# Order of loads and stores in the sync engine's queue for the expert blocks

A Trainium2 kernel in raw Bass, reviewed for correctness before it was run.

## The reference

~~~python
import numpy as np
import jax
import jax.numpy as jnp
def _softmax(x, axis=-1):
    return jax.nn.softmax(x, axis=axis)
def _gelu(x):
    return jax.nn.gelu(x, approximate=True)
def _silu(x):
    return jax.nn.silu(x)
def _sigmoid(x):
    return jax.nn.sigmoid(x)
def _layernorm(x, axis=-1, eps=1e-05):
    m = jnp.mean(x, axis=axis, keepdims=True)
    v = jnp.var(x, axis=axis, keepdims=True)
    return (x - m) / jnp.sqrt(v + eps)
def _scatter_add(tgt, idx, src, axis=0):
    return tgt.at[idx].add(src)
def _segment_sum(src, seg, n):
    return jax.ops.segment_sum(src, seg, n)
kernel_name = 'mk_flamingo_gated_d2_seqx_r8_35eef1'
def setup_inputs(seed: int=0):
    np.random.seed(seed)
    _w = jnp.asarray
    def _rec_inputs():
        import jax
        import jax.numpy as jnp
        _rk = jax.random.key(seed)
        x = 7.22e-05 + 1 * jax.random.normal(jax.random.fold_in(_rk, 1), (128, 64, 128), jnp.float32)
        _lenS = 64 - jax.random.randint(jax.random.fold_in(_rk, 7), (128,), 0, max(1, 64 // 4) + 1, jnp.int32)
        _lenS2 = 64 - jax.random.randint(jax.random.fold_in(_rk, 8), (128,), 0, max(1, 64 // 4) + 1, jnp.int32)
        _ctx_1024P = jax.random.normal(jax.random.fold_in(_rk, 11), (128, 16, 128), jnp.float32)
        _ctx_1024c = jax.random.dirichlet(jax.random.fold_in(_rk, 511), 0.3 * jnp.ones((16,), jnp.float32), (128, 64))
        _ctx_1024t = jnp.einsum('bsk,bkd->bsd', _ctx_1024c, _ctx_1024P)
        _ctx_1024t = _ctx_1024t * jax.lax.rsqrt(jnp.mean(jnp.square(_ctx_1024t)) + 1e-12) * 0.953939
        ctx_1024 = 4.13588e-05 + 0.999923 * (_ctx_1024t + 0.3 * jax.random.normal(jax.random.fold_in(_rk, 611), (128, 64, 128), jnp.float32))
        _g = jax.random.normal(jax.random.fold_in(_rk, 9001), (2, 2), jnp.float32)
        _g = jnp.sign(_g) * jnp.maximum(jnp.abs(_g), 1.0) + (_g == 0) * 1.0
        g_xattn = _g[0]
        g_ffn = _g[1]
        return (x, ctx_1024, g_xattn, g_ffn)
    x, ctx_1024, g_xattn, g_ffn = _rec_inputs()
    def _L0_xattn_setup():
        import jax, jax.numpy as jnp
        import numpy as np
        DIM = 128
        NHEADS = 16
        HEAD_DIM = DIM // NHEADS
        def _split_heads(x):
            B, S, _ = x.shape
            return x.reshape(B, S, NHEADS, HEAD_DIM).transpose(0, 2, 1, 3)
        key = jax.random.key(seed)
        ks = jax.random.split(key, 11)
        B, S = (4, 256)
        scale = 1.0 / np.sqrt(DIM)
        inp = {'Q': jax.random.normal(ks[0], (B, S, DIM), jnp.float32), 'K': jax.random.normal(ks[1], (B, S, DIM), jnp.float32), 'V': jax.random.normal(ks[2], (B, S, DIM), jnp.float32), 'Wq': jax.random.normal(ks[3], (DIM, DIM), jnp.float32) * scale, 'bq': jnp.zeros((DIM,), jnp.float32), 'Wk': jax.random.normal(ks[4], (DIM, DIM), jnp.float32) * scale, 'bk': jnp.zeros((DIM,), jnp.float32), 'Wv': jax.random.normal(ks[5], (DIM, DIM), jnp.float32) * scale, 'bv': jnp.zeros((DIM,), jnp.float32), 'Wo': jax.random.normal(ks[6], (DIM, DIM), jnp.float32) * scale, 'bo': jnp.zeros((DIM,), jnp.float32)}
        return inp
    _L0_xattn_all = _L0_xattn_setup()
    _L0_xattn_in = {k: v for k, v in _L0_xattn_all.items() if k in ('Wq', 'bq', 'Wk', 'bk', 'Wv', 'bv', 'Wo', 'bo')}
    del _L0_xattn_all
    def _L0_ffn_setup():
        import math
        import jax, jax.numpy as jnp
        import numpy as np
        E = 8
        TOPK = 2
        CF = 1.25
        EPS = 1e-05
        NEG = -1e+30
        def _layer_norm(x, gamma, beta):
            mu = jnp.mean(x, axis=-1, keepdims=True)
            var = jnp.mean((x - mu) ** 2, axis=-1, keepdims=True)
            return (x - mu) * jax.lax.rsqrt(var + EPS) * gamma + beta
        key = jax.random.key(seed)
        ks = jax.random.split(key, 8)
        B, S, H, F = (4, 256, 128, 512)
        hidden_states = jax.random.normal(ks[0], (B, S, H), jnp.float32)
        token_mask = jnp.ones((B, S), jnp.int32)
        Wr = jax.random.normal(ks[1], (H, E), jnp.float32) * 0.001
        br = jnp.zeros((E,), jnp.float32)
        W1 = jax.random.normal(ks[2], (E, H, F), jnp.float32) * (1.0 / np.sqrt(H))
        b1 = jax.random.normal(ks[3], (E, F), jnp.float32) * 0.01
        W2 = jax.random.normal(ks[4], (E, F, H), jnp.float32) * (1.0 / np.sqrt(F))
        b2 = jax.random.normal(ks[5], (E, H), jnp.float32) * 0.01
        gamma = jnp.ones((H,), jnp.float32)
        beta = jnp.zeros((H,), jnp.float32)
        return {'hidden_states': hidden_states, 'Wr': Wr, 'br': br, 'W1': W1, 'b1': b1, 'W2': W2, 'b2': b2, 'gamma': gamma, 'beta': beta, 'token_mask': token_mask}
    _L0_ffn_all = _L0_ffn_setup()
    _L0_ffn_in = {k: v for k, v in _L0_ffn_all.items() if k in ('Wr', 'br', 'W1', 'b1', 'W2', 'b2', 'gamma', 'beta', 'token_mask')}
    del _L0_ffn_all
    def _L1_xattn_setup():
        import jax, jax.numpy as jnp
        import numpy as np
        D_MODEL = 128
        N_HEADS = 16
        SPARSITY_FACTOR = 4
        HEAD_DIM = D_MODEL // N_HEADS
        SCALE = HEAD_DIM ** (-0.5)
        def _band_mask(seq_len: int, stride: int) -> jnp.ndarray:
            i = jnp.arange(seq_len)[:, None]
            j = jnp.arange(seq_len)[None, :]
            return jnp.abs(i - j) <= stride
        key = jax.random.key(seed)
        kq, kk, kv = jax.random.split(key, 3)
        B, S = (32, 128)
        q = jax.random.normal(kq, (B, S, D_MODEL), dtype=jnp.float32)
        k = jax.random.normal(kk, (B, S, D_MODEL), dtype=jnp.float32)
        v = jax.random.normal(kv, (B, S, D_MODEL), dtype=jnp.float32)
        return {'q': q, 'k': k, 'v': v}
    _L1_xattn_all = _L1_xattn_setup()
    _L1_xattn_in = {k: v for k, v in _L1_xattn_all.items() if k in ()}
    del _L1_xattn_all
    def _L1_ffn_setup():
        import jax, jax.numpy as jnp
        import numpy as np
        import math
        HID, HD, E, MIN_E = (128, 128, 16, 2)
        B, T = (4, 256)
        IS_CAUSAL = True
        def _l2norm(x, axis):
            return x / jnp.sqrt(jnp.sum(x * x, axis=axis, keepdims=True) + 1e-12)
        def _gating(hidden_states, sim_matrix, gates):
            b, t, c = hidden_states.shape
            flat = hidden_states.reshape(b * t, c)
            logits = _l2norm(flat, -1) @ _l2norm(sim_matrix, 0) - jax.nn.sigmoid(gates)
            gated = jax.nn.relu(logits)
            mask = (gated > 0).astype(gated.dtype)
            inactive = jnp.sum(mask, axis=1) == 0
            _, top_idx = jax.lax.top_k(logits, MIN_E)
            fb = jnp.sum(jax.nn.one_hot(top_idx, E, dtype=mask.dtype), axis=1)
            mask = mask + inactive[:, None].astype(mask.dtype) * fb
            masked = jnp.where(mask > 0, gated, -jnp.inf)
            probs = jax.nn.softmax(masked, axis=-1)
            return probs
        key = jax.random.key(seed)
        ks = jax.random.split(key, 6)
        a_qkv = math.sqrt(6.0 / (HID + HD))
        a_o = math.sqrt(6.0 / (HD + HID))
        return {'hidden_states': jax.random.normal(ks[0], (B, T, HID), jnp.float32), 'sim_matrix': jax.random.normal(ks[1], (HID, E), jnp.float32), 'gates': jnp.zeros((E,), jnp.float32), 'q_proj': jax.random.uniform(ks[2], (E, HID, HD), jnp.float32, -a_qkv, a_qkv), 'k_proj': jax.random.uniform(ks[3], (E, HID, HD), jnp.float32, -a_qkv, a_qkv), 'v_proj': jax.random.uniform(ks[4], (E, HID, HD), jnp.float32, -a_qkv, a_qkv), 'o_proj': jax.random.uniform(ks[5], (E, HD, HID), jnp.float32, -a_o, a_o)}
    _L1_ffn_all = _L1_ffn_setup()
    _L1_ffn_in = {k: v for k, v in _L1_ffn_all.items() if k in ('sim_matrix', 'gates', 'q_proj', 'k_proj', 'v_proj', 'o_proj')}
    del _L1_ffn_all
    return {'x': x, 'ctx_1024': ctx_1024, 'g_xattn': g_xattn, 'g_ffn': g_ffn, 'L0_xattn_Wq': _L0_xattn_in['Wq'], 'L0_xattn_bq': _L0_xattn_in['bq'], 'L0_xattn_Wk': _L0_xattn_in['Wk'], 'L0_xattn_bk': _L0_xattn_in['bk'], 'L0_xattn_Wv': _L0_xattn_in['Wv'], 'L0_xattn_bv': _L0_xattn_in['bv'], 'L0_xattn_Wo': _L0_xattn_in['Wo'], 'L0_xattn_bo': _L0_xattn_in['bo'], 'L0_ffn_Wr': _L0_ffn_in['Wr'], 'L0_ffn_br': _L0_ffn_in['br'], 'L0_ffn_W1': _L0_ffn_in['W1'], 'L0_ffn_b1': _L0_ffn_in['b1'], 'L0_ffn_W2': _L0_ffn_in['W2'], 'L0_ffn_b2': _L0_ffn_in['b2'], 'L0_ffn_gamma': _L0_ffn_in['gamma'], 'L0_ffn_beta': _L0_ffn_in['beta'], 'L0_ffn_token_mask': _L0_ffn_in['token_mask'], 'L1_ffn_sim_matrix': _L1_ffn_in['sim_matrix'], 'L1_ffn_gates': _L1_ffn_in['gates'], 'L1_ffn_q_proj': _L1_ffn_in['q_proj'], 'L1_ffn_k_proj': _L1_ffn_in['k_proj'], 'L1_ffn_v_proj': _L1_ffn_in['v_proj'], 'L1_ffn_o_proj': _L1_ffn_in['o_proj']}
def reference(x, ctx_1024, g_xattn, g_ffn, L0_xattn_Wq, L0_xattn_bq, L0_xattn_Wk, L0_xattn_bk, L0_xattn_Wv, L0_xattn_bv, L0_xattn_Wo, L0_xattn_bo, L0_ffn_Wr, L0_ffn_br, L0_ffn_W1, L0_ffn_b1, L0_ffn_W2, L0_ffn_b2, L0_ffn_gamma, L0_ffn_beta, L0_ffn_token_mask, L1_ffn_sim_matrix, L1_ffn_gates, L1_ffn_q_proj, L1_ffn_k_proj, L1_ffn_v_proj, L1_ffn_o_proj):
    import jax
    import jax.numpy as jnp
    def _L0_xattn_ref(Q, K, V, Wq, bq, Wk, bk, Wv, bv, Wo, bo):
        import jax, jax.numpy as jnp
        import numpy as np
        DIM = 128
        NHEADS = 16
        HEAD_DIM = DIM // NHEADS
        def _split_heads(x):
            B, S, _ = x.shape
            return x.reshape(B, S, NHEADS, HEAD_DIM).transpose(0, 2, 1, 3)
        q = _split_heads(Q @ Wq + bq)
        k = _split_heads(K @ Wk + bk)
        v = _split_heads(V @ Wv + bv)
        scores = jnp.einsum('bhqd,bhkd->bhqk', q, k) / np.sqrt(HEAD_DIM)
        attn = jax.nn.softmax(scores, axis=-1)
        out = jnp.einsum('bhqk,bhkd->bhqd', attn, v)
        B, H, S, hd = out.shape
        out = out.transpose(0, 2, 1, 3).reshape(B, S, H * hd)
        return out @ Wo + bo
    def _L0_ffn_ref(hidden_states, Wr, br, W1, b1, W2, b2, gamma, beta, token_mask):
        import math
        import jax, jax.numpy as jnp
        import numpy as np
        E = 8
        TOPK = 2
        CF = 1.25
        EPS = 1e-05
        NEG = -1e+30
        def _layer_norm(x, gamma, beta):
            mu = jnp.mean(x, axis=-1, keepdims=True)
            var = jnp.mean((x - mu) ** 2, axis=-1, keepdims=True)
            return (x - mu) * jax.lax.rsqrt(var + EPS) * gamma + beta
        B, S, H = hidden_states.shape
        x = hidden_states.reshape(-1, H)
        N = x.shape[0]
        logits = x @ Wr + br
        top_vals, top_idx = jax.lax.top_k(logits, TOPK)
        w = jax.nn.softmax(top_vals, axis=-1)
        flat_idx = top_idx.reshape(-1)
        flat_tok = jnp.repeat(jnp.arange(N), TOPK)
        w_flat = w.reshape(-1)
        cap = max(int(math.ceil(N / E * CF)), 1)
        key_mat = jnp.where(flat_idx[None, :] == jnp.arange(E)[:, None], w_flat[None, :], NEG)
        kv, ki = jax.lax.top_k(key_mat, cap)
        valid = kv > NEG / 2
        tok = flat_tok[ki]
        gate = jnp.where(valid, w_flat[ki], 0.0)
        xe = x[tok]
        h1 = jnp.einsum('ech,ehf->ecf', xe, W1) + b1[:, None, :]
        h1 = jax.nn.gelu(h1, approximate=False)
        y = jnp.einsum('ecf,efh->ech', h1, W2) + b2[:, None, :]
        out = jnp.zeros_like(x).at[tok.reshape(-1)].add((y * gate[..., None]).reshape(-1, H))
        out = out.reshape(B, S, H) + hidden_states
        return _layer_norm(out, gamma, beta)
    def _L1_xattn_ref(q, k, v):
        import jax, jax.numpy as jnp
        import numpy as np
        D_MODEL = 128
        N_HEADS = 16
        SPARSITY_FACTOR = 4
        HEAD_DIM = D_MODEL // N_HEADS
        SCALE = HEAD_DIM ** (-0.5)
        def _band_mask(seq_len: int, stride: int) -> jnp.ndarray:
            i = jnp.arange(seq_len)[:, None]
            j = jnp.arange(seq_len)[None, :]
            return jnp.abs(i - j) <= stride
        B, S, _ = q.shape
        qh = q.reshape(B, S, N_HEADS, HEAD_DIM).transpose(0, 2, 1, 3)
        kh = k.reshape(B, S, N_HEADS, HEAD_DIM).transpose(0, 2, 1, 3)
        vh = v.reshape(B, S, N_HEADS, HEAD_DIM).transpose(0, 2, 1, 3)
        scores = jnp.einsum('bhqd,bhkd->bhqk', qh, kh) * SCALE
        mask = _band_mask(S, SPARSITY_FACTOR)
        scores = jnp.where(mask, scores, -jnp.inf)
        weights = jax.nn.softmax(scores, axis=-1)
        out = jnp.einsum('bhqk,bhkd->bhqd', weights, vh)
        return out.transpose(0, 2, 1, 3).reshape(B, S, D_MODEL)
    def _L1_ffn_ref(hidden_states, sim_matrix, gates, q_proj, k_proj, v_proj, o_proj):
        import jax, jax.numpy as jnp
        import numpy as np
        import math
        HID, HD, E, MIN_E = (128, 128, 16, 2)
        B, T = (4, 256)
        IS_CAUSAL = True
        def _l2norm(x, axis):
            return x / jnp.sqrt(jnp.sum(x * x, axis=axis, keepdims=True) + 1e-12)
        def _gating(hidden_states, sim_matrix, gates):
            b, t, c = hidden_states.shape
            flat = hidden_states.reshape(b * t, c)
            logits = _l2norm(flat, -1) @ _l2norm(sim_matrix, 0) - jax.nn.sigmoid(gates)
            gated = jax.nn.relu(logits)
            mask = (gated > 0).astype(gated.dtype)
            inactive = jnp.sum(mask, axis=1) == 0
            _, top_idx = jax.lax.top_k(logits, MIN_E)
            fb = jnp.sum(jax.nn.one_hot(top_idx, E, dtype=mask.dtype), axis=1)
            mask = mask + inactive[:, None].astype(mask.dtype) * fb
            masked = jnp.where(mask > 0, gated, -jnp.inf)
            probs = jax.nn.softmax(masked, axis=-1)
            return probs
        b, t, c = hidden_states.shape
        rw = _gating(hidden_states, sim_matrix, gates).reshape(b, t, E)
        q = jnp.einsum('btc,ech,bte->bth', hidden_states, q_proj, rw)
        k = jnp.einsum('btc,ech,bte->bth', hidden_states, k_proj, rw)
        v = jnp.einsum('btc,ech,bte->bth', hidden_states, v_proj, rw)
        scale = 1.0 / math.sqrt(HD)
        scores = jnp.einsum('bqh,bkh->bqk', q, k) * scale
        if IS_CAUSAL:
            causal = jnp.tril(jnp.ones((t, t), dtype=bool))
            scores = jnp.where(causal[None], scores, -jnp.inf)
        attn = jax.nn.softmax(scores, axis=-1)
        ao = jnp.einsum('bqk,bkh->bqh', attn, v)
        out = jnp.einsum('bth,ehc,bte->btc', ao, o_proj, rw)
        return out
    x = x + jnp.tanh(g_xattn[0]) * _L0_xattn_ref(_layernorm(x, axis=-1), ctx_1024, ctx_1024, L0_xattn_Wq, L0_xattn_bq, L0_xattn_Wk, L0_xattn_bk, L0_xattn_Wv, L0_xattn_bv, L0_xattn_Wo, L0_xattn_bo)
    x = x + jnp.tanh(g_ffn[0]) * _L0_ffn_ref(_layernorm(x, axis=-1), L0_ffn_Wr, L0_ffn_br, L0_ffn_W1, L0_ffn_b1, L0_ffn_W2, L0_ffn_b2, L0_ffn_gamma, L0_ffn_beta, L0_ffn_token_mask)
    x = x + jnp.tanh(g_xattn[1]) * _L1_xattn_ref(_layernorm(x, axis=-1), ctx_1024, ctx_1024)
    x = x + jnp.tanh(g_ffn[1]) * _L1_ffn_ref(_layernorm(x, axis=-1), L1_ffn_sim_matrix, L1_ffn_gates, L1_ffn_q_proj, L1_ffn_k_proj, L1_ffn_v_proj, L1_ffn_o_proj)
    return x
_drawn_inputs = setup_inputs
def setup_inputs(seed=0):
    import zlib
    import numpy as np
    out = dict(_drawn_inputs(seed))
    spreads = {'g_ffn': (-1.0, 0.2),
     'L0_xattn_bq': (0.0, 0.1),
     'L0_xattn_bk': (0.0, 0.8),
     'L0_xattn_bv': (0.0, 0.1),
     'L0_xattn_bo': (0.0, 0.1),
     'L0_ffn_br': (0.0, 0.1),
     'L0_ffn_gamma': (1.0, 0.2),
     'L0_ffn_beta': (0.0, 0.1),
     'L1_ffn_gates': (0.0, 0.1)}
    factors = {'L0_ffn_b1': 4.62, 'L0_ffn_b2': 3.679}
    for name, (base, spread) in spreads.items():
        noise = np.random.default_rng([zlib.crc32(name.encode()), seed]).standard_normal(out[name].shape)
        drawn = base * np.exp(spread * noise) if base else spread * noise
        out[name] = jnp.asarray(drawn.astype(out[name].dtype))
    for name, factor in factors.items():
        out[name] = (out[name] * factor).astype(out[name].dtype)
    return out
~~~

## The kernel before

This version passed the check below.

Parts that the change does not touch are left out, as marked.

~~~python
from contextlib import ExitStack
import concourse.bass as bass
from concourse import mybir
ALU = mybir.AluOpType
ACT = mybir.ActivationFunctionType
F32 = mybir.dt.float32
BF16 = mybir.dt.bfloat16
I32 = mybir.dt.int32
U32 = mybir.dt.uint32
AX = mybir.AxisListType
P = 128
B, SEQ, DM = 128, 64, 128
N = B * SEQ
T = N // P
NH = 16
HD = DM // NH
SCALE = float(HD) ** -0.5
G = 4
E0, F0 = 8, 512
FB = F0 // P
CAP = 1280
ROWS = E0 * CAP
XT = CAP // 256
BLOCKS = 2 * XT
E1 = 16
EPS = 1e-5
BAND = 4
NEG = -1.0e30
LOWEST = -3.0e38
SATURATED = 16.635532
E_LAG = 3
RING = 8
SKIP = 1 << 20
W1COL = HD + 1
C = 2
def build(nc, x, ctx_in, g_xattn, g_ffn, Wq, bq, Wk, bk, Wv, bv, Wo, bo, Wr, br, W1, b1, W2, b2,
          gamma, beta, token_mask, sim_matrix, gates, q_proj, k_proj, v_proj, o_proj, out):
    with ExitStack() as stack:
        def sb(name, shape, dt=F32):
            return stack.enter_context(nc.sbuf_tensor(name, shape, dt))
        def sem(name):
            return stack.enter_context(nc.semaphore(name))
# ... lines 43 to 46 left out
        routed = nc.dram_tensor("routed_rows", [ROWS, DM], F32, kind="Internal").ap()
        expert_out = nc.dram_tensor("expert_rows", [ROWS, DM], F32, kind="Internal").ap()
# ... lines 49 to 184 left out
        prn = sb("prn", [P, P])
        prT = sb("prT", [P, P])
        aoT = sb("aoT", [P, P])
        rwt = sb("rwt", [P, E1])
        z = part(1, E1, DM)
        zsum = sb("zsum", [P, DM])
        result = sb("result", [P, 2, DM])
        psS = stack.enter_context(nc.psum_tensor("psS", [P, G, 512], F32))
        psT = stack.enter_context(nc.psum_tensor("psT", [P, 512], F32))
        psP = stack.enter_context(nc.psum_tensor("psP", [P, 512], F32))
        psR = stack.enter_context(nc.psum_tensor("psR", [P, 512], F32))
        psO = stack.enter_context(nc.psum_tensor("psO", [P, 512], F32))
        o_ps = psO[:, 0:NH * W1COL].rearrange("p (h w) -> p h w", w=W1COL)
        y_ps = psO[:, 272:400]
        zb = (psP, psR, psO)
        lg_ps = psO[:, 400:400 + E1]
        loads = sem("loads")
        made = sem("made")
        consts = sem("consts")
        prep = sem("prep")
        tanhs = sem("tanhs")
        x_in = sem("x_in")
        ctx_s = [sem(f"ctx_s{j}") for j in range(2)]
        variances = sem("variances")
        roots = sem("roots")
        x_norm = sem("x_norm")
        xc_ps = sem("xc_ps")
        xc_sb = sem("xc_sb")
        proj = sem("proj")
        qx_w = sem("qx_w")
        kT_w = sem("kT_w")
        vx_w = sem("vx_w")
        scores = sem("scores")
        shifted = sem("shifted")
        probs = sem("probs")
        pT_ps = sem("pT_ps")
        pT_sb = sem("pT_sb")
        av = sem("av")
        o_norm = sem("o_norm")
        oT_p = sem("oT_p")
        oT_s = sem("oT_s")
        y_p = sem("y_p")
        y_s = sem("y_s")
        h_norm = sem("h_norm")
        h_kept = sem("h_kept")
        hT_p = sem("hT_p")
        hT_s = sem("hT_s")
        lg_p = sem("lg_p")
        lg_s = sem("lg_s")
        top = sem("top")
        top_kept = sem("top_kept")
        out_s = sem("out_s")
        searched = sem("searched")
        counted = sem("counted")
        simprep = sem("simprep")
        gexp_s = sem("gexp_s")
        routes_d = sem("routes_d")
        zeroed = sem("zeroed")
        staged_s = sem("staged_s")
        put = [sem(f"put{j}") for j in range(RING)]
        taken = sem("taken")
        w_in = [sem(f"w_in{j}") for j in range(2)]
        rows_in_s = [sem(f"rows_in_s{j}") for j in range(2)]
        seen = sem("seen")
        rT_ps = sem("rT_ps")
        rT_sb = sem("rT_sb")
        hid_ps = sem("hid_ps")
        hid_sb = sem("hid_sb")
        yrow_ps = sem("yrow_ps")
        yrow_sb = sem("yrow_sb")
        rows_out_s = [sem(f"rows_out_s{j}") for j in range(2)]
        fetch_idx = sem("fetch_idx")
        fetched_s = [sem(f"fetched_s{j}") for j in range(2)]
        merged = sem("merged")
        moe_n = sem("moe_n")
        squares_s = sem("squares_s")
        norm_s = sem("norm_s")
        x2_s = sem("x2_s")
        vdup_s = [sem(f"vdup_s{j}") for j in range(2)]
        g_in = sem("g_in")
        g_ex = sem("g_ex")
        rw_s = sem("rw_s")
        ewts = sem("ewts")
        xs_s = sem("xs_s")
        xsT_p = sem("xsT_p")
        xsT_s = sem("xsT_s")
        qkv_p = sem("qkv_p")
        qkv_s = sem("qkv_s")
        qkT_p = sem("qkT_p")
        qkT_s = sem("qkT_s")
        sc_p = sem("sc_p")
        sc_m = sem("sc_m")
        pr_e = sem("pr_e")
        pr_s = sem("pr_s")
        prT_p = sem("prT_p")
        prT_s = sem("prT_s")
        ao_p = sem("ao_p")
        ao_s = sem("ao_s")
        z_p = sem("z_p")
        z_s = sem("z_s")
        res_s = sem("res_s")
        res_out = [sem(f"res_out{j}") for j in range(2)]
        LOOPED = [*ctx_s, variances, roots, x_norm, xc_ps, xc_sb, proj, qx_w, kT_w, vx_w, scores, shifted, probs, pT_ps,
                  pT_sb, av, o_norm, oT_p, oT_s, y_p, y_s, h_norm, h_kept, hT_p, hT_s, lg_p, lg_s, top, top_kept,
                  searched, counted, staged_s, taken, *w_in, *rows_in_s, rT_ps, rT_sb, hid_ps, hid_sb, yrow_ps,
                  yrow_sb, *rows_out_s, fetch_idx, merged, moe_n, x2_s, squares_s, norm_s, *vdup_s, g_in, g_ex, rw_s, xs_s, xsT_p, xsT_s,
                  qkv_p, qkv_s, qkT_p, qkT_s, sc_p, sc_m, pr_e, pr_s, prT_p, prT_s, ao_p, ao_s, z_p, z_s, res_s,
                  *res_out]
        def number(k, off):
            return off if k is None else k * 2 + off
        def tile(a, k, off):
            if k is None:
                return a[:, off]
            half = a[:, :, :].rearrange("p (k j) d -> p k j d", j=2)
            return half[:, bass.ds(k + off // 2, 1), off % 2, :].rearrange("p o d -> p (o d)")
        def after(engine, semaphore, count):
            if not isinstance(count, int) or count > 0:
                engine.wait_ge(semaphore, count + C)
        def upto(count, total):
            return min(count, total) if isinstance(count, int) else count
        def run_steps(engine, first, last, before, behind, step):
            lo = -before
            hi = T - 1 - behind
            hi -= (hi - lo + 1) % 2
            for s in range(first, lo):
                step(None, s)
            with engine.Fori(0, (hi - lo + 1) // 2) as k:
                for j in range(2):
                    step(k, lo + j)
            for s in range(hi + 1, last + 1):
                step(None, s)
        def bcast(v, n):
            return v.rearrange("(o n) -> o n", o=1).broadcast_to([P, n])
        LOADS = [
            (wq_sb[:, :], Wq), (wk_sb[:, :], Wk), (wv_sb[:, :], Wv), (wo_sb[:, :], Wo), (wr_sb[:, :], Wr),
            (bq_sb[:, :], bq.rearrange("(n o) -> n o", o=1)), (bk_sb[:, :], bk.rearrange("(n o) -> n o", o=1)),
            (bv_sb[:, 0, :], bcast(bv, DM)), (bv_sb[:, 1, :], bcast(bv, DM)), (bo_sb[:, :], bcast(bo, DM)),
            (br_sb[:, :], bcast(br, E0)), (gamma_sb[:, :], bcast(gamma, DM)), (beta_sb[:, :], bcast(beta, DM)),
            (sim_sb[:, :], sim_matrix), (sig[:, :], bcast(gates, E1)),
            (g_sb[:, 0:2], bcast(g_xattn, 2)), (g_sb[:, 2:4], bcast(g_ffn, 2)),
        ]
        block = stack.enter_context(nc.Block())
        @block.sync
        def _(sp):
            for s in LOOPED:
                sp.sem_inc(s, C)
            for dst, src in LOADS:
                sp.dma_start(dst, src).then_inc(loads, 16)
            sp.dma_start(xres[:, 0:4, :], x_d[:, 0:4, :]).then_inc(x_in, 16)
            def load_ctx(k, off):
                i = number(k, off)
                after(sp, xc_ps, i - 1)
                sp.dma_start(ctok[:, off % 2, :], tile(ctx_d, k, off)).then_inc(ctx_s[off % 2], 16)
            for i in range(2):
                load_ctx(None, i)
            sp.wait_ge(x_in, 16)
            sp.dma_start(xres[:, 4:T, :], x_d[:, 4:T, :]).then_inc(x_in, 16)
            with sp.Fori(0, T // 2 - 1) as k:
                for j in range(2):
                    load_ctx(k, 2 + j)
            sp.wait_ge(made, 2)
            for c in range(ROWS // P // 16):
                sp.dma_start(routed.rearrange("(p r) d -> p (r d)", p=P)[:, c * 2048:(c + 1) * 2048], zero1[:, :]).then_inc(zeroed, 16)
            for e3, w in enumerate((q_proj, k_proj, v_proj)):
                sp.dma_start(wqkv[:, :, e3 * DM:(e3 + 1) * DM], w.rearrange("e c h -> c e h")).then_inc(ewts, 16)
            sp.dma_start(wo1[:, :, :], o_proj.rearrange("e h c -> h e c")).then_inc(ewts, 16)
            for s in put:
                sp.wait_ge(s, 32 * T // RING)
            w1_d = W1.rearrange("(k j) c f -> k j c f", j=2)
            w2_d = W2.rearrange("(k j) (f p) c -> k j p f c", j=2, p=P)
            b1_d = b1.rearrange("(k j) (f p) -> k j p f", j=2, p=P)
            b2_d = b2.rearrange("(k j) (o c) -> k j o c", j=2, o=1)
            in_d = routed.rearrange("(k j m r p) d -> k j m p r d", j=2, m=XT, r=2, p=P)
            out_rows_d = expert_out.rearrange("(k j m r p) d -> k j m p r d", j=2, m=XT, r=2, p=P)
            def store_rows(k, t):
                after(sp, yrow_sb, k * BLOCKS + t + 1)
                sp.sem_inc(seen, 1)
                sp.dma_start(out_rows_d[bass.ds(k, 1), t // XT, t % XT].rearrange("o p r d -> (o p) r d"),
                             rows_out[:, t % 2, :, :]).then_inc(rows_out_s[t % 2], 16)
            def load_weights(k, j, done, ahead=0):
                one = bass.ds(k, 1)
                after(sp, yrow_ps, done)
                sp.dma_start(w1_sb[:, j, :], w1_d[ahead:][one, j].rearrange("o c f -> (o c) f")).then_inc(w_in[j], 16)
                sp.dma_start(w2_sb[:, j, :, :], w2_d[ahead:][one, j].rearrange("o p f c -> (o p) f c")).then_inc(w_in[j], 16)
                with nc.allow_non_contiguous_dma(reason="one bias per partition"):
                    sp.dma_start(b1_sb[:, j, :], b1_d[ahead:][one, j].rearrange("o p f -> (o p) f")).then_inc(w_in[j], 16)
                sp.dma_start(b2_sb[:, j, :], b2_d[ahead:][one, j].rearrange("o q c -> (o q) c").broadcast_to([P, DM])).then_inc(w_in[j], 16)
            def load_rows(k, t, ahead=0):
                after(sp, rT_ps, (k * BLOCKS) + (ahead * BLOCKS + t - 1))
                sp.dma_start(rows_in[:, t % 2, :, :], in_d[ahead:][bass.ds(k, 1), t // XT, t % XT].rearrange("o p r d -> (o p) r d")).then_inc(rows_in_s[t % 2], 16)
            def two_experts(k, last):
                for t in range(BLOCKS):
                    if t == 1:
                        load_weights(k, 1, k * BLOCKS)
                    if t == XT + 1 and not last:
                        load_weights(k, 0, k * BLOCKS + XT, ahead=1)
                    if t + 2 < BLOCKS:
                        load_rows(k, t + 2)
                    elif not last:
                        load_rows(k, t + 2 - BLOCKS, ahead=1)
                    store_rows(k, t)
            load_weights(0, 0, 0)
            for t in range(2):
                load_rows(0, t)
            with sp.Fori(0, E0 // 2 - 1) as k:
                two_experts(k, False)
            two_experts(E0 // 2 - 1, True)
            for s in rows_out_s:
                sp.wait_ge(s, 16 * XT * (E0 // 2) + C)
            def load_ctx2(k, off):
                i = number(k, off)
                after(sp, xc_ps, T + i - 1)
                sp.dma_start(ctok[:, off % 2, :], tile(ctx_d, k, off)).then_inc(ctx_s[off % 2], 16)
                after(sp, vx_w, 2 * T + i * 2 - 2)
                half = ctxdup_d.rearrange("s (k j) b d -> s k j b d", j=2)[:, :, off % 2]
                src = half[:, off // 2] if k is None else half[:, bass.ds(k + off // 2, 1)].rearrange("s o b d -> s (o b) d")
                for h in range(2):
                    sp.dma_start(vdup[h * SEQ:(h + 1) * SEQ, off % 2, :, :], src).then_inc(vdup_s[off % 2], 16)
            def step(k, off):
                if k is not None or 0 <= off + 3 < T:
                    load_ctx2(k, off + 3)
                if k is not None or 0 <= off - 5 < T:
                    after(sp, res_s, number(k, off) - 4)
                    sp.dma_start(tile(out_d, k, off - 5), result[:, (off - 5) % 2, :]).then_inc(res_out[(off - 5) % 2], 16)
            run_steps(sp, -3, T + 4, -5, 3, step)
            for s in res_out:
                sp.wait_ge(s, 16 * (T // 2) + C)
        @block.gpsimd
        def _(pool):
            steps = []
            def make(instruction):
                instruction.then_inc(made, 1)
                steps.append(1)
                pool.wait_ge(made, len(steps))
            make(pool.memset(ones[:, :], 1.0))
            make(pool.memset(zero1[:, :], 0.0))
            make(pool.memset(powr[:, :], -0.5))
            make(pool.affine_select(out=ident[:, :], in_=ones[:, :], pattern=[[-1, P]], compare_op=ALU.is_equal,
                                    fill=0.0, base=0, channel_multiplier=1))
            make(pool.affine_select(out=before[:, :], in_=ones[:, :], pattern=[[1, P]], compare_op=ALU.is_gt,
                                    fill=0.0, base=0, channel_multiplier=-1))
            make(pool.affine_select(out=causal[:, :], in_=zero1[:, 0:P], pattern=[[-1, P]], compare_op=ALU.is_ge,
                                    fill=NEG, base=0, channel_multiplier=1))
            make(pool.memset(causal[SEQ:P, 0:SEQ], NEG))
            for h in range(2):
                rows = slice(h * SEQ, (h + 1) * SEQ)
                make(pool.affine_select(out=band[rows, :], in_=zero1[rows, 0:SEQ], pattern=[[-1, SEQ]],
                                        compare_op=ALU.is_ge, fill=NEG, base=BAND, channel_multiplier=1))
                make(pool.affine_select(out=band[rows, :], in_=band[rows, :], pattern=[[1, SEQ]],
                                        compare_op=ALU.is_ge, fill=NEG, base=BAND, channel_multiplier=-1))
            make(pool.iota(iota8[:, :], pattern=[[1, E0]], base=0, channel_multiplier=0,
                           allow_small_or_imprecise_dtypes=True))
            make(pool.iota(iota16[:, :], pattern=[[1, E1]], base=0, channel_multiplier=0,
                           allow_small_or_imprecise_dtypes=True))
            make(pool.iota(caps[:, :], pattern=[[CAP, E0]], base=0, channel_multiplier=0,
                           allow_small_or_imprecise_dtypes=True))
            def step(k, off):
                n = number(k, off)
                after(pool, variances, n + 3)
                pool.tensor_tensor(root[:, 0:2], veps[:, 0:2], powr[:, 0:2], ALU.pow).then_inc(roots, 1)
                if k is not None or 0 <= off - 3 < T:
                    after(pool, top, 2 * n - 4)
                    pool.sem_inc(taken, 1)
                    pool.tensor_copy(tile(topv, k, off - 3), mx8[:, 0:2]).then_inc(top_kept, 1)
                    pool.tensor_copy(tile(topi, k, off - 3), ix8[:, 0:2]).then_inc(top_kept, 1)
                if k is not None or 0 <= off - 2 < T:
                    after(pool, h_norm, n - 1)
                    pool.sem_inc(taken, 1)
                    pool.tensor_copy(tile(hres, k, off - 2), hn[:, :]).then_inc(h_kept, 1)
            run_steps(pool, -2, T + 2, -3, 2, step)
            pool.wait_ge(simprep, 2)
            pool.tensor_tensor(simsq[:, :], simsq[:, :], powr[:, 0:E1], ALU.pow).then_inc(simprep, 1)
            pool.wait_ge(zeroed, 16 * (ROWS // P // 16))
            with pool.Fori(0, T // RING) as k:
                for j in range(RING):
                    pool.wait_ge(staged_s, k * (2 * RING) + 2 * j + 2 + C)
                    pool.sem_inc(taken, 1)
                    for slot in range(2):
                        pool.indirect_dma_start(
                            out=routed, out_offset=bass.IndirectOffsetOnAxis(ap=staged_row[:, j, slot:slot + 1], axis=0),
                            in_=staged[:, j, :], in_offset=None, bounds_check=ROWS - 1, oob_is_err=False).then_inc(put[j], 16)
            for s in rows_out_s:
                pool.wait_ge(s, 16 * XT * (E0 // 2) + C)
            def fetch(k, off):
                i = number(k, off)
                after(pool, merged, i - 1)
                pool.sem_inc(taken, 1)
                pool.tensor_copy(fetch_row[:, off % 2, :], tile(get_row, k, off)).then_inc(fetch_idx, 1)
                after(pool, fetch_idx, i + 1)
                pool.sem_inc(taken, 1)
                for slot in range(2):
                    pool.indirect_dma_start(
                        out=fetched[:, off % 2, slot, :], out_offset=None, in_=expert_out,
                        in_offset=bass.IndirectOffsetOnAxis(ap=fetch_row[:, off % 2, slot:slot + 1], axis=0)).then_inc(fetched_s[off % 2], 16)
            def step(k, off):
                n = number(k, off)
                after(pool, variances, T + 5 + n + 5)
                pool.tensor_tensor(root[:, :], veps[:, :], powr[:, 0:3], ALU.pow).then_inc(roots, 1)
                if k is not None or 0 <= off + 4 < T:
                    xt = tile(xres, k, off + 4)
                    after(pool, moe_n, n + 5)
                    pool.sem_inc(taken, 1)
                    pool.tensor_tensor(moen[:, :], moen[:, :], tggamma[:, :], ALU.mult)
                    pool.tensor_tensor(xt, xt, tgbeta[:, :], ALU.add).then_inc(x2_s, 1)
                    after(pool, x2_s, 2 * n + 9)
                    pool.sem_inc(taken, 1)
                    pool.tensor_tensor(xt, xt, moen[:, :], ALU.add).then_inc(x2_s, 1)
                if k is not None or 0 <= off < T:
                    after(pool, squares_s, n + 1)
                    after(pool, lg_s, T + n)
                    pool.tensor_tensor(norm[:, :], squares[:, :], powr[:, 0:1], ALU.pow).then_inc(norm_s, 1)
                    after(pool, h_norm, T + n + 1)
                    pool.sem_inc(taken, 1)
                    pool.tensor_copy(tile(hres, k, off), hn[:, :]).then_inc(h_kept, 1)
                if k is not None or 0 <= off + 6 < T:
                    fetch(k, off + 6)
            for i in range(2):
                fetch(None, i)
            run_steps(pool, -4, T + 1, -2, 6, step)
        MADE = 14
        @block.vector
        def _(dve):
            dve.wait_ge(made, MADE)
            dve.wait_ge(loads, 16 * len(LOADS))
            dve.tensor_reduce(headmask4[:, :], ident[:, :].rearrange("p (g h d) -> p h g d", g=G, h=4),
                              AX.XY, ALU.add).then_inc(prep, 1)
            dve.wait_ge(prep, 1)
            for b in range(2):
                dve.tensor_copy(headmask[:, b, :, :], headmask4[:, :].unsqueeze(2).broadcast_to([P, 4, SEQ])).then_inc(prep, 1)
            dve.tensor_copy(ident_bf[:, :], ident[:, :]).then_inc(prep, 1)
            dve.tensor_copy(ones_bf[:, :], ones[:, :]).then_inc(prep, 1)
            dve.memset(vx[:, :, :, :, :, :, :], 0.0).then_inc(prep, 1)
            dve.wait_ge(prep, 6)
            for h in range(2):
                dve.memset(vx[h * SEQ:(h + 1) * SEQ, :, :, :, :, h, HD].rearrange("p u b g h -> p (u b g h)"), 1.0).then_inc(prep, 1)
            dve.wait_ge(tanhs, 1)
            dve.tensor_scalar(tgbo[:, :], bo_sb[:, :], tg[:, 0:1], None, ALU.mult).then_inc(prep, 1)
            dve.wait_ge(prep, 9)
            dve.tensor_copy(mx[:, 0:1], tg[:, 0:1]).then_inc(consts, 1)
            dve.memset(mv[:, :, :], 1.0)
            dve.memset(veps[:, :], 1.0)
            dve.drain()
            s4 = psS[:, :, 0:2 * P].rearrange("p g (a k) -> p g a k", k=SEQ)
            def maxima(i):
                after(dve, scores, i + 1)
                dve.tensor_reduce(mx[:, :].rearrange("p (g a) -> p g a", g=G), s4, AX.X, ALU.max)
            def shift_scores(i, buffer):
                after(dve, pT_ps, 2 * i - 2)
                dve.tensor_tensor(es[:, buffer].rearrange("p g b (a k) -> p g (b a) k", k=SEQ), s4,
                                  mx[:, :].rearrange("p (g a) -> p g a", g=G).unsqueeze(3).broadcast_to([P, G, 4, SEQ]),
                                  ALU.subtract).then_inc(shifted, 1)
            def norm_heads():
                dve.reciprocal(rc[:, :], o_ps[:, :, HD])
                dve.drain()
                dve.tensor_tensor(osb[:, :, :], o_ps[:, :, 0:HD], rc[:, :].unsqueeze(2).broadcast_to([P, NH, HD]),
                                  ALU.mult).then_inc(o_norm, 1)
            def step(k, off):
                n = number(k, off)
                def has(lag):
                    return k is not None or 0 <= off + lag < T
                if has(1):
                    after(dve, proj, n + 2)
                    for h in range(2):
                        rows = slice(h * SEQ, (h + 1) * SEQ)
                        v = psP[rows, 2 * P:4 * P].rearrange("p (b g j h d) -> p (b g) j h d", b=2, g=G, j=2, h=2)[:, :, h, :, :]
                        bvv = bv_sb[rows, :, :].rearrange("p b (g j h d) -> p (b g) j h d", g=G, j=2, h=2)[:, :, h, :, :]
                        after(dve, av, n)
                        dst = vx[rows, (off + 1) % 2, :, :, :, h, 0:HD].rearrange("p b g h d -> p (b g) h d")
                        dve.tensor_tensor(dst, v, bvv, ALU.add).then_inc(vx_w, 1)
                if has(-1):
                    after(dve, av, n)
                if has(-2):
                    after(dve, y_p, n - 1)
                if has(-3):
                    after(dve, lg_p, n - 2)
                if has(-1):
                    after(dve, oT_p, n - 1)
                    norm_heads()
                if has(-2):
                    dve.scalar_tensor_tensor(ytmp[:, :], y_ps, tg[:, 0:1], tgbo[:, :], ALU.mult, ALU.add).then_inc(y_s, 1)
                if has(-3):
                    after(dve, top_kept, 2 * n - 6)
                    dve.tensor_tensor(lg[:, :], psO[:, 400:400 + E0], br_sb[:, :], ALU.add).then_inc(lg_s, 1)
                dve.drain()
                if has(-2):
                    x1 = tile(xres, k, off - 2)
                    dve.tensor_tensor(x1, x1, ytmp[:, :], ALU.add)
                if has(2):
                    dve.bn_stats(stats[:, 0, :], tile(xres, k, off + 2))
                if has(-3):
                    dve.max(mx8[:, :], lg[:, :]).then_inc(top, 1)
                dve.drain()
                if has(-2):
                    dve.bn_stats(stats[:, 1, :], x1)
                if has(2):
                    dve.bn_aggr(mv[:, 0, :], stats[:, 0, :])
                if has(-3):
                    dve.max_index(ix8[:, :], mx8[:, :], lg[:, :]).then_inc(top, 1)
                dve.drain()
                if has(-2):
                    dve.bn_aggr(mv[:, 1, :], stats[:, 1, :])
# ... lines 586 to 738 left out
            def add_bias(k, t):
                n = k * BLOCKS + t
                dve.wait_ge(yrow_ps, n + 1 + C)
                dve.wait_ge(rows_out_s[t % 2], k * (16 * XT) + 16 * (t // 2) + C)
                dve.tensor_tensor(rows_out[:, t % 2, :, :], yb[t % 2][:, 0:2 * P].rearrange("p (r d) -> p r d", r=2),
                                  b2_sb[:, t // XT, :].unsqueeze(1).broadcast_to([P, 2, DM]), ALU.add).then_inc(yrow_sb, 1)
            def keep_turned_rows(k, t):
                n = k * BLOCKS + t
                after(dve, rT_ps, n + 1)
                after(dve, hid_ps, n - 1)
                dve.tensor_copy(rowsT[:, t % 2, :], tb[t % 2][:, 0:2 * P]).then_inc(rT_sb, 1)
            with dve.Fori(0, E0 // 2) as k:
                keep_turned_rows(k, 0)
                for t in range(BLOCKS):
                    if t + 1 < BLOCKS:
                        keep_turned_rows(k, t + 1)
                    if t % XT == 0:
                        dve.wait_ge(w_in[t // XT], k * 64 + 64 + C)
                    if t >= 1:
                        add_bias(k, t - 1)
                add_bias(k, BLOCKS - 1)
            def weigh(k, off):
                i = number(k, off)
# ... lines 762 to 892 left out
        def _(act):
# ... lines 894 to 935 left out
            with act.Fori(0, E0 // 2) as k:
                for t in range(BLOCKS):
                    j = t // XT
                    n = k * BLOCKS + t
                    if t % XT == 0:
                        act.wait_ge(w_in[j], k * 64 + 64 + C)
# ... lines 942 to 1009 left out
        def _(pe):
# ... lines 1011 to 1100 left out
            def turn_rows(k, t):
                after(pe, rT_sb, k * BLOCKS + t - 1)
                pe.wait_ge(rows_in_s[t % 2], k * (16 * XT) + 16 * (t // 2) + 16 + C)
                for r in range(2):
                    w = pe.transpose(tb[t % 2][:, r * P:(r + 1) * P], rows_in[:, t % 2, r, :], ident[:, :])
                w.then_inc(rT_ps, 1)
            def hidden_products(k, t):
                n = k * BLOCKS + t
                if t % XT == 0:
                    pe.wait_ge(w_in[t // XT], k * 64 + 64 + C)
# ... lines 1111 to 1116 left out
            def expert_out_rows(k, t):
                n = k * BLOCKS + t
                after(pe, hid_sb, n + 1)
                after(pe, yrow_sb, n - 1)
# ... lines 1121 to 1125 left out
            with pe.Fori(0, E0 // 2) as k:
                turn_rows(k, 0)
                for t in range(BLOCKS):
                    if t + 1 < BLOCKS:
                        turn_rows(k, t + 1)
                    hidden_products(k, t)
                    if t >= 1:
                        expert_out_rows(k, t - 1)
                expert_out_rows(k, BLOCKS - 1)
            def turn_shares(i, c):
                for e in range(4 * c, 4 * c + 4):
# ... lines 1137 to 1231 left out
_INS = ['x', 'ctx_1024', 'g_xattn', 'g_ffn', 'L0_xattn_Wq', 'L0_xattn_bq', 'L0_xattn_Wk', 'L0_xattn_bk', 'L0_xattn_Wv',
# ... lines 1233 to 1235 left out
_OUTS = [((128, 64, 128), 'float32')]
def kernel(**inputs):
# ... lines 1238 to 1243 left out
    for name in _INS:
        a = _np.ascontiguousarray(inputs[name])
        arrays[f"in_{name}_dram"] = a
        args.append(nc.dram_tensor(f"in_{name}_dram", a.shape, _mybir.dt.from_np(a.dtype), kind="ExternalInput").ap())
    for i, (shape, dtype) in enumerate(_OUTS):
        dt = _mybir.dt.from_np(_np.dtype(dtype))
        args.append(nc.dram_tensor(f"out_{i}_dram", shape, dt, kind="ExternalOutput").ap())
# ... lines 1251 to 1255 left out
~~~

## The change

The sync engine feeds the expert phase: it prefetches row blocks and expert weights and writes finished blocks back to `expert_out`. Each store used to follow the load for two blocks ahead, so the queue sat waiting for block `t` to finish before it could issue the next load. The change holds each store back by two blocks and drains the last two at the end of each pair of experts. Loads can then run ahead of the compute, and stores are issued when their results are already available.

~~~diff
--- before.py
+++ after.py
@@ -381,8 +381,11 @@
                     if t + 2 < BLOCKS:
                         load_rows(k, t + 2)
                     elif not last:
                         load_rows(k, t + 2 - BLOCKS, ahead=1)
+                    if t >= 2:
+                        store_rows(k, t - 2)
+                for t in range(BLOCKS - 2, BLOCKS):
                     store_rows(k, t)
             load_weights(0, 0, 0)
             for t in range(2):
                 load_rows(0, t)
~~~

## The check

The check is the build for the chip, then a run in the instruction-level simulator with its race detector on. The run must end, and the outputs must be finite and agree with the reference within bounds. The ways it can end:

A. it passes
B. a data race: two accesses to the same memory (SBUF, PSUM or DRAM) that nothing orders, a PSUM bank conflict among them
C. a semaphore race: a wait that different increments can meet, or an increment or clear that is not ordered with a wait and can change what the wait sees
D. deadlock or hang: instructions wait on each other for ever, whether the build finds the cycle, the simulator stops, or the run times out
E. NaN or inf turns up in an output or on the way
F. wrong values: finite, but they differ from the reference by more than the check allows
G. a read of memory that was never written or still holds another tile's data, or an access out of bounds
H. the build refuses the kernel: no space, an operand or instruction that the hardware rules do not allow, or a check of the builder such as low-precision accumulation
I. the chip stops the program with an error

## The review, before the run

The numbers are `XT` = 5, `BLOCKS` = 10 and four pairs, with the constant `C` dropped. SP now runs, at step `t`, an optional `load_weights`, the load of block `t+2`, then the store of block `t-2`. Stores 8 and 9 come after the loop.

**Deadlock.** `add_bias(m)` waits for store `m-2`, which SP issues at step `m` after load `m+2`. That load waits `rT_ps >= m+1`, meaning block `m` is turned. PE turns block `m` in its loop step `m-1`, and none of that needs `add_bias(m)`.
- At step 6, `load_weights(k, 0, k * BLOCKS + XT, ahead=1)` now really waits for `expert_out_rows(4)`. That needs `hid_sb` 5, and `add_bias(2)` through `after(pe, yrow_sb, n - 1)`. It also needs load 6 (SP step 4) and `w_in[1]` (SP step 1), and store 0 (step 2) releases `add_bias(2)`. All of these precede step 6, so there is no cycle.

**Counts.** Each pair still issues ten stores, five per parity, so `16 * XT * (E0 // 2)` at the end holds. `w_in` still gains 64 per expert load.

**`rows_out`.** DVE writes half `t%2` after `rows_out_s[t % 2]` shows store `t-2` landed. The store waits `yrow_sb >= n+1`. Safe, and two stores of one parity are never in flight together.

**`rows_in`.** Load `t+2` waits until block `t` is turned, and PE waits on `rows_in_s`. Safe.

**PSUM `tb`, `yb` and `rowsT`.** `after(pe, rT_sb, ...)`, `after(pe, yrow_sb, n - 1)` and `after(dve, hid_ps, n - 1)` guard them with no help from SP. The `hid` guards are partly out of view.

**Weight buffers.** `load_weights` guards four buffers with one wait, `after(sp, yrow_ps, done)`, so each reader has to be checked.
- `w1_sb` and `w2_sb` are read by PE. `yrow_ps >= k*10+5` means PE has finished with expert half 0. Safe.
- `b1_sb` belongs to the activation stage before `hid_sb`. PE waited on `hid_sb` before raising `yrow_ps`, so it is ordered through PE.
- `b2_sb` is read by DVE in `add_bias`, as `b2_sb[:, t // XT, :]`. That read comes after `yrow_ps` and is reported by `yrow_sb`.

**Half 1 of `b2_sb`.** It is reloaded at step 1 of the next pair. Stores 8 and 9 of the previous pair have already made SP wait for every `yrow_sb` of that pair. Safe.

**Half 0 of `b2_sb`.** It is reloaded at step 6 for k = 0, 1, 2, and its last reader is `add_bias(k, 4)`.
- Before the change, step 5 had executed `store_rows(k, 5)`, whose wait is `yrow_sb >= k*10+6`. That covered `add_bias(4)`.
- Now step 5 executes `store_rows(k, 3)`, which waits only for `yrow_sb >= k*10+4`, meaning blocks 0 to 3. The wait in `load_weights` is `yrow_ps >= k*10+5`, the same event that lets `add_bias(4)` begin.
- The load at step 5 waits on `rT_ps` and adds nothing about DVE. PE's own wait before `expert_out_rows(4)` reaches only `add_bias(2)`.

So the DMA into `b2_sb[:, 0, :]` and the DVE read in `add_bias(4)` are released by the same increment, and no semaphore joins them. Three other DMAs are issued ahead of the bias load, so the bytes may usually arrive late enough and the values may look right. That is timing, not order. The Trainium skill's overview says engines synchronise only through semaphores, and a race detector that follows them should report this write after read.

The place that deserves least trust is `load_weights` at `t == XT + 1`, for `b2_sb`. Its guard would have to include `yrow_sb >= k*BLOCKS + XT`.

**Shapes, numerics, uninitialised reads.** No operand changed, and every load and store index is the same as before.

Chances: A 8%, B 84%, C 3%, D 2%, E 0%, F 2%, G 1%, H 0%, I 0%.

Forecast: B

## The result

The version failed with a data race.

~~~text
RaceCondition: Single-core race (core 0)
WRITE(b2_sb) without proper synchronization with prior op READ(b2_sb) which is DVE instruction #1783, but this WRITE is only synchronized with DVE instructions through #1781. The current op is SDMA packets on HWDGE queue of SP (qSPDynamicHW) engines 0,1,2,3,4,5,6,7,8,9,10,11,12,13,14,15 (#112 on engine 0).
Prior Instruction I-1977 : DVE TensorTensor wait:S[rows_out_s0]>=R[DVE_tmp_1974] out=[dt.float32@rows_out_set:[[512, 128], [1, 256]]] in=[dt.float32@psR_set:[[512, 128], [1, 256]], dt.float32@b2_sb_set:[[256, 128], [0, 2], [1, 128]]] op=AluOpType.add  update:S[yrow_sb]++1
Current Instruction I-318 :  SP DMACopy out=[dt.float32@b2_sb_set:[[256, 128], [1, 128]], R64[SP_bcreg0_lo:SP_bcreg0_hi]] in=[dt.float32@in_L0_ffn_b2_dram_set:R[SP_tmp_316][[0, 128], [1, 128]], R64[SP_bcreg0_lo:SP_bcreg0_hi]] queue=qSPDynamicHW mode=Copy oob_is_err=True cce_op=AluOpType.bypass single_packet=False ant_dge_precooked=True  update:S[w_in0]+=16
Prior Instruction Traceback:
  File 
~~~

## The repair

A later version passed the same check. Against the failing version:

~~~diff
--- before.py
+++ after.py
@@ -357,32 +357,32 @@
             in_d = routed.rearrange("(k j m r p) d -> k j m p r d", j=2, m=XT, r=2, p=P)
             out_rows_d = expert_out.rearrange("(k j m r p) d -> k j m p r d", j=2, m=XT, r=2, p=P)
             def store_rows(k, t):
                 after(sp, yrow_sb, k * BLOCKS + t + 1)
                 sp.sem_inc(seen, 1)
                 sp.dma_start(out_rows_d[bass.ds(k, 1), t // XT, t % XT].rearrange("o p r d -> (o p) r d"),
                              rows_out[:, t % 2, :, :]).then_inc(rows_out_s[t % 2], 16)
             def load_weights(k, j, done, ahead=0):
                 one = bass.ds(k, 1)
-                after(sp, yrow_ps, done)
+                after(sp, yrow_sb, done)
                 sp.dma_start(w1_sb[:, j, :], w1_d[ahead:][one, j].rearrange("o c f -> (o c) f")).then_inc(w_in[j], 16)
                 sp.dma_start(w2_sb[:, j, :, :], w2_d[ahead:][one, j].rearrange("o p f c -> (o p) f c")).then_inc(w_in[j], 16)
                 with nc.allow_non_contiguous_dma(reason="one bias per partition"):
                     sp.dma_start(b1_sb[:, j, :], b1_d[ahead:][one, j].rearrange("o p f -> (o p) f")).then_inc(w_in[j], 16)
                 sp.dma_start(b2_sb[:, j, :], b2_d[ahead:][one, j].rearrange("o q c -> (o q) c").broadcast_to([P, DM])).then_inc(w_in[j], 16)
             def load_rows(k, t, ahead=0):
                 after(sp, rT_ps, (k * BLOCKS) + (ahead * BLOCKS + t - 1))
                 sp.dma_start(rows_in[:, t % 2, :, :], in_d[ahead:][bass.ds(k, 1), t // XT, t % XT].rearrange("o p r d -> (o p) r d")).then_inc(rows_in_s[t % 2], 16)
             def two_experts(k, last):
                 for t in range(BLOCKS):
                     if t == 1:
                         load_weights(k, 1, k * BLOCKS)
-                    if t == XT + 1 and not last:
+                    if t == XT + 2 and not last:
                         load_weights(k, 0, k * BLOCKS + XT, ahead=1)
                     if t + 2 < BLOCKS:
                         load_rows(k, t + 2)
                     elif not last:
                         load_rows(k, t + 2 - BLOCKS, ahead=1)
                     if t >= 2:
                         store_rows(k, t - 2)
                 for t in range(BLOCKS - 2, BLOCKS):
                     store_rows(k, t)
~~~

## Which parts matter

Each of these was run through the same check:

- only the part of the repair at lines 366 to 366 (from `after(sp, yrow_ps, done)`) of the failing version: passed the check
- only the part of the repair at lines 379 to 379 (from `if t == XT + 1 and not last:`) of the failing version: passed the check

## Why

The change moved each store two blocks later, and one of those stores had been guarding `b2_sb`.

`load_weights` overwrites four buffers behind one wait, `after(sp, yrow_ps, done)`. PE raises `yrow_ps` when a block's output rows are in PSUM. DVE reads `b2_sb` only after that, in `add_bias`, which starts with `dve.wait_ge(yrow_ps, n + 1 + C)` and ends by raising `yrow_sb`. So `yrow_ps` tells SP that the bias read may begin, not that it is over.

Count the half 0 reload, with `XT` = 5, `BLOCKS` = 10 and `C` dropped. It runs at `t == XT + 1`, step 6, with `done` = 10k + 5. Half 0's last reader is `add_bias(k, 4)`.

- Before the change, step 5 ended with `store_rows(k, 5)`, which waits for `yrow_sb` at 10k + 6. That covered `add_bias(4)`, so the weak guard did no harm.
- After it, step 5 ends with `store_rows(k, 3)`, which waits only for 10k + 4, that is, through `add_bias(3)`.
- The reload's own wait, `yrow_ps` at 10k + 5, is also what `add_bias(4)` waits for. Nothing then orders the DMA after that read.

The message fits. The write updates `w_in0`, so it fills half 0. Its source address is in a register, which points to the reload inside the loop; the initial load also comes before any read. The prior DVE instruction waits on `rows_out_s0`, so its block is even. Of half 0's even blocks 0, 2 and 4, only 4 lies beyond the wait of store 3.

The message says DVE is synchronised through #1781, while the read is #1783. Between `add_bias(3)` and `add_bias(4)` DVE issues one compute instruction, the copy in `keep_turned_rows(k, 6)`. If the numbers count such instructions, #1781 is `add_bias(3)`. The message does not state that numbering.

The repair has two parts, and each passed the check alone.

- `after(sp, yrow_sb, done)` makes the guard name the last reader. At 10k + 5 it means `add_bias(4)` is done. DVE waited for `yrow_ps` before that add, so PE's reads of `w1_sb` and `w2_sb` stay covered.
- `if t == XT + 2 and not last:` moves the reload to step 7. Step 6 has by then executed `store_rows(k, 4)`, which waits for `yrow_sb` at 10k + 5. The SP queue supplies the missing order, although the guard still names `yrow_ps`.

Both are cures: in each, SP has waited for the read to finish before it issues the DMA. Neither merely silences the detector. With both, the order is enforced twice. The first is sturdier by reading, because the second again rests on where a store stands in the queue, which is how the fault arose. The half 1 reload at step 1 was never exposed: stores 8 and 9 of the previous pair already bring `yrow_sb` to 10k.

The evidence does not settle whether the simulated values would have been wrong, or what either placement costs in time.

## On a chip

By the code the hazard is real: if the bias DMA lands before or during `add_bias(k, 4)`, some or all of that block gets the next pair's expert bias in place of its own. The Trainium skill's overview says engines run in parallel and synchronise only through semaphores, and none orders this write after this read. Whether the bytes would arrive early enough on a chip is not shown; the bias DMA is the last of four that SP issues there.

## The review in hindsight

The review was right in letter, buffer and block. The deciding step was to refuse one guard for four buffers: "`load_weights` guards four buffers with one wait, `after(sp, yrow_ps, done)`, so each reader has to be checked." It then compared what SP had waited for at step 5 before the change (`yrow_sb` at 10k + 6) and after it (10k + 4). It set both against `add_bias(4)`, which brings `yrow_sb` to 10k + 5.

Two statements need a qualification. "Its guard would have to include `yrow_sb >= k*BLOCKS + XT`" names one cure for a reload left at `t == XT + 1`, but it is not the only cure. Moving the reload to `t == XT + 2` with the `yrow_ps` guard unchanged also passed, because `store_rows(k, 4)` then stands before it in the SP queue.

The review also called the DMA and the read "released by the same increment". `add_bias` waits in addition on `rows_out_s[t % 2]`, so the read may start later still. That widens the hazard rather than closing it.

## What to carry to other kernels

When instructions in one engine's queue are reordered, list the waits that the moved ones carried and ask which later instructions relied on having passed them. A store's wait can be the only thing that protects an unrelated buffer. When one wait guards the refill of several buffers, find the last reader of each buffer and the semaphore raised when that read completes; a semaphore that starts the reader does not show that it has finished.
